# Main edge loop: the last gather step of two blocks per lap moves from the Pool queue to per-row DMAs on the SP and ACT queues, with new counts and a peeled last lap

A Trainium2 kernel in raw Bass, reviewed for correctness before it was run.

## The reference

~~~python
import numpy as np
import jax
import jax.numpy as jnp
def _softmax(x, axis=-1):
    return jax.nn.softmax(x, axis=axis)
def _gelu(x):
    return jax.nn.gelu(x, approximate=True)
def _silu(x):
    return jax.nn.silu(x)
def _sigmoid(x):
    return jax.nn.sigmoid(x)
def _layernorm(x, axis=-1, eps=1e-05):
    m = jnp.mean(x, axis=axis, keepdims=True)
    v = jnp.var(x, axis=axis, keepdims=True)
    return (x - m) / jnp.sqrt(v + eps)
def _scatter_add(tgt, idx, src, axis=0):
    return tgt.at[idx].add(src)
def _segment_sum(src, seg, n):
    return jax.ops.segment_sum(src, seg, n)
kernel_name = 'mk_gnn_preln_d1_gnn_r8_49c34e'
def setup_inputs(seed: int=0):
    np.random.seed(seed)
    _w = jnp.asarray
    def _rec_inputs():
        import jax
        import jax.numpy as jnp
        _gk = jax.random.key(seed)
        x = -0.000202 + 1 * jax.random.normal(jax.random.fold_in(_gk, 1), (12500, 128), jnp.float32)
        _s = jax.random.randint(jax.random.fold_in(_gk, 2), (200000,), 0, 12500, jnp.int32)
        _d = jax.random.randint(jax.random.fold_in(_gk, 3), (200000,), 0, 12500, jnp.int32)
        _loop = jnp.arange(12500, dtype=jnp.int32)
        src = jnp.concatenate([_s, _d, _loop])
        dst = jnp.concatenate([_d, _s, _loop])
        _o = jnp.argsort(dst, stable=True)
        src = src[_o]
        dst = dst[_o]
        edge_attr_64 = 0.000155561 + 1.00019 * jax.random.normal(jax.random.fold_in(_gk, 11), (412500, 64), jnp.float32)
        return (x, src, dst, edge_attr_64)
    x, src, dst, edge_attr_64 = _rec_inputs()
    def _L0_gnn_setup():
        import jax, jax.numpy as jnp
        import numpy as np
        N_NODES, N_EDGES = (6250, 75000)
        NODE_DIM, EDGE_DIM = (128, 64)
        H, HD = (4, 32)
        key = jax.random.key(seed)
        k = jax.random.split(key, 6)
        node_features = jax.random.normal(k[0], (N_NODES, NODE_DIM), jnp.float32)
        edge_indices = jax.random.randint(k[1], (2, N_EDGES), 0, N_NODES, jnp.int32)
        edge_features = jax.random.normal(k[2], (N_EDGES, EDGE_DIM), jnp.float32)
        W_node = jax.random.normal(k[3], (H * HD, NODE_DIM), jnp.float32) / np.sqrt(NODE_DIM).astype(np.float32)
        W_edge = jax.random.normal(k[4], (H * HD, EDGE_DIM), jnp.float32) / np.sqrt(EDGE_DIM).astype(np.float32)
        a = jax.random.normal(k[5], (H, 3 * HD), jnp.float32)
        return {'node_features': node_features, 'edge_indices': edge_indices, 'edge_features': edge_features, 'W_node': W_node, 'W_edge': W_edge, 'a': a}
    _L0_gnn_all = _L0_gnn_setup()
    _L0_gnn_in = {k: v for k, v in _L0_gnn_all.items() if k in ('W_node', 'W_edge', 'a')}
    del _L0_gnn_all
    return {'x': x, 'src': src, 'dst': dst, 'edge_attr_64': edge_attr_64, 'L0_gnn_W_node': _L0_gnn_in['W_node'], 'L0_gnn_W_edge': _L0_gnn_in['W_edge'], 'L0_gnn_a': _L0_gnn_in['a']}
def reference(x, src, dst, edge_attr_64, L0_gnn_W_node, L0_gnn_W_edge, L0_gnn_a):
    import jax
    import jax.numpy as jnp
    def _L0_gnn_ref(node_features, edge_indices, edge_features, W_node, W_edge, a):
        import jax, jax.numpy as jnp
        import numpy as np
        N_NODES, N_EDGES = (6250, 75000)
        NODE_DIM, EDGE_DIM = (128, 64)
        H, HD = (4, 32)
        num_nodes = node_features.shape[0]
        num_edges = edge_indices.shape[1]
        h = (node_features @ W_node.T).reshape(num_nodes, H, HD)
        e = (edge_features @ W_edge.T).reshape(num_edges, H, HD)
        src, tgt = (edge_indices[0], edge_indices[1])
        h_src = h[src]
        h_tgt = h[tgt]
        att_in = jnp.concatenate([h_src, h_tgt, e], axis=-1)
        att = jnp.sum(att_in * a, axis=-1)
        att = jnp.where(att > 0, att, 0.2 * att)
        m = jnp.maximum(jax.ops.segment_max(att, tgt, num_segments=num_nodes), 0.0)
        ex = jnp.exp(att - m[tgt])
        ones = jnp.ones((num_edges,), node_features.dtype)
        deg = jax.ops.segment_sum(ones, tgt, num_segments=num_nodes)
        denom = jax.ops.segment_sum(ex, tgt, num_segments=num_nodes) + (num_edges - deg)[:, None] * jnp.exp(-m)
        w = ex / denom[tgt]
        h_prime = jax.ops.segment_sum(w[:, :, None] * h_src, tgt, num_segments=num_nodes)
        return h_prime.reshape(num_nodes, H * HD)
    edge_index = jnp.stack([src, dst])
    h = jnp.maximum(_layernorm(x, axis=-1), 0.0)
    x = x + _L0_gnn_ref(h, edge_index, edge_attr_64, L0_gnn_W_node, L0_gnn_W_edge, L0_gnn_a)
    return x
_drawn_inputs = setup_inputs
def setup_inputs(seed=0):
    import zlib
    import numpy as np
    out = dict(_drawn_inputs(seed))
    spreads = {}
    factors = {}
    for name, (base, spread) in spreads.items():
        noise = np.random.default_rng([zlib.crc32(name.encode()), seed]).standard_normal(out[name].shape)
        drawn = base * np.exp(spread * noise) if base else spread * noise
        out[name] = jnp.asarray(drawn.astype(out[name].dtype))
    for name, factor in factors.items():
        out[name] = (out[name] * factor).astype(out[name].dtype)
    return out
~~~

## The kernel before

This version passed the check below.

Parts that the change does not touch are left out, as marked.

~~~python
import concourse.bass as bass
from concourse import mybir
from contextlib import ExitStack
P = 128
N = 12500
E = 412500
D = 128
H = 4
HD = 32
K = 64
W = 98
NP = P * W
T = 3224
KB = 13
BLOCKS = T // KB
PAIRS2 = BLOCKS // 2
SLOTS = 4
HB = HD + 1
VAL = H * HB
ROW = VAL + H
COL = KB + 1
CL = 512
CE = P * T // CL
SENTINEL = 16000
BIG = 2.0 ** 126
EPS = 1e-5
NG = 7
STEPS = W // NG
UN = 8
ITERS = BLOCKS // UN
RING = 8
PIECES = 8
PT = T // PIECES
def graph_attention_kernel(nc, x, x_t, src, dstf, dst16, lasts, ends, first, ea, w_node, w_node_t, a_blk, we2,
                           ident_c, centre_c, cols_c, out):
    fp32, bf16, i32, i16 = mybir.dt.float32, mybir.dt.bfloat16, mybir.dt.int32, mybir.dt.int16
    ALU = mybir.AluOpType
    ACT = mybir.ActivationFunctionType
    ds = bass.ds
    rows = nc.dram_tensor("rows_scratch", [NP, ROW], fp32).ap()
    tnode_d = nc.dram_tensor("tnode_scratch", [NP, H], fp32).ap()
    rest_d = nc.dram_tensor("rest_scratch", [NP, 1], fp32).ap()
    tdst_d = nc.dram_tensor("tdst_scratch", [P * T + NP, H], fp32).ap()
    state_d = nc.dram_tensor("state_scratch", [P * T + 1, ROW], fp32).ap()
    ctx = ExitStack()
    with ctx:
        def sb(name, shape, dt):
            return ctx.enter_context(nc.sbuf_tensor(name, shape, dt))
        def ps(name, cols):
            return ctx.enter_context(nc.psum_tensor(name, [P, cols], fp32))
        def sem(name):
            return ctx.enter_context(nc.semaphore(name))
        big = sb("big", [P, T * H], fp32)
        td = big[:, :].rearrange("p (t h) -> p t h", h=H)
        hT = big[:, 0:NP]
        xr = big[:, 0:NP].rearrange("p (w d) -> p w d", d=D)
        idx = sb("idx", [P, 2, SLOTS * KB], i32)
        slots = sb("slots", [P, SLOTS * KB, ROW], fp32)
        V = sb("V", [P, 2, ROW * COL], fp32)
        R = sb("R", [P, 2, KB, ROW], fp32)
        eab = sb("eab", [P, 2, KB * P], fp32)
        pen = sb("pen", [P, BLOCKS, H, COL], bf16)
        pen_a = sb("pen_a", [P, T], bf16)
        att = sb("att", [P, H * COL], fp32)
        z = sb("z", [P, H * KB], fp32)
        z2 = sb("z2", [P, H * KB], fp32)
        dm = sb("dm", [P, H * KB], fp32)
        D1 = sb("D1", [P, 2, H * KB], fp32)
        D2 = sb("D2", [P, 2, H * COL], fp32)
        w_att = sb("w_att", [P, 2 * H], fp32)
        w_ext = sb("w_ext", [P, D + 2 * H], fp32)
        w_raw = sb("w_raw", [P, D], fp32)
        we_raw = sb("we_raw", [P, 2 * K], fp32)
        a_sb = sb("a_sb", [P, 3 * H], fp32)
        ident = sb("ident", [P, P], fp32)
        centre = sb("centre", [P, P], fp32)
        cols = sb("cols", [P, W + 4], fp32)
        last_b = sb("last_b", [P, CL], fp32)
        half_n = sb("half_n", [P, W + 1], fp32)
        sgn = sb("sgn", [P, W + 1], fp32)
        chunk_i = sb("chunk_i", [P, W + 1], i32)
        within = sb("within", [P, W + 1], fp32)
        cnt = sb("cnt", [P, W + 1], fp32)
        deg = sb("deg", [P, W], fp32)
        none_f = sb("none_f", [P, W], fp32)
        pick = sb("pick", [P, W], fp32)
        put_i = sb("put_i", [P, W], i32)
        get_i = sb("get_i", [P, W], i32)
        rest = sb("rest", [P, W], fp32)
        tnode = sb("tnode", [P, W, H], fp32)
# ... lines 91 to 96 left out
        ends_s = sb("ends_s", [P, 4], fp32)
        first_i = sb("first_i", [P, 1], i32)
        t_first = sb("t_first", [P, H], fp32)
        x_first = sb("x_first", [P, D], fp32)
        rest_first = sb("rest_first", [P, 1], fp32)
        s_first = sb("s_first", [P, ROW], fp32)
        flag = sb("flag", [P, 8], fp32)
        fe_i = sb("fe_i", [P, 1], i32)
        fix_i = sb("fix_i", [P, 1], i32)
        assert UN % (2 * SLOTS) == 0 and BLOCKS % UN == 0 and T % PIECES == 0
        slot_flat = slots[:, :, :].rearrange("p a b -> p (a b)")
        sq = [slot_flat[:, k * NG * P:(k + 1) * NG * P] for k in range(2)]
        row_t = [slot_flat[:, 2 * NG * P + k * NG * ROW:2 * NG * P + (k + 1) * NG * ROW].rearrange("p (w r) -> p w r", r=ROW)
# ... lines 110 to 114 left out
        junk = pen[:, :, :, :].rearrange("p a b c -> p (a b c)")
        junk_a = [junk[:, k * CL:(k + 1) * CL] for k in range(9)]
        junk_v = [junk[:, 9 * CL + k * CE:9 * CL + (k + 1) * CE] for k in range(RING)]
        junk_w = V[:, 1, :].bitcast(bf16)[:, 0:T]
        A = ps("A", 2048)
        ps_ae = [ps("ae0", 512), ps("ae1", 512)]
        ps_w = ps("wexp", 512)
        ps_x = ps("extra", 512)
        a_all = A[:, 0:VAL * COL]
        w_exp = [ps_w[:, 0:H * KB], ps_x[:, 0:H * KB]]
        var_p = [ps_x[:, 0:W // 2], ps_w[:, 0:W // 2]]
        centred = [A[:, k * 1024:k * 1024 + NG * P] for k in range(2)]
        WE = D + 2 * H
        proj = [(0, 3, ps_ae[0]), (3, 6, ps_ae[1]), (6, 7, ps_w)]
        loaded_x = [sem(f"loaded_x{k}") for k in range(STEPS)]
        loaded_w, loaded_ends, loaded_dst, loaded_lasts = (
            sem("loaded_w"), sem("loaded_ends"), sem("loaded_dst"), sem("loaded_lasts"))
        filled, tdst_filled, zeroed, zero_stored = sem("filled"), sem("tdst_filled"), sem("zeroed"), sem("zero_stored")
        half_done, w_done, w_copied, consts = sem("half_done"), sem("w_done"), sem("w_copied"), sem("consts")
        centre_done, squared, var_done, var_copied, std_done, projected, rows_ready = (
            sem("centre_done"), sem("squared"), sem("var_done"), sem("var_copied"), sem("std_done"),
            sem("projected"), sem("rows_ready"))
        rows_stored = [sem(f"rows_stored{k}") for k in range(2)]
        chunk_ready, chunk_dma, chunk_used = sem("chunk_ready"), [sem(f"chunk_dma{k}") for k in range(RING)], sem("chunk_used")
        put_ready, tnode_stored, scattered, rest_ready, rest_stored = (
            sem("put_ready"), sem("tnode_stored"), sem("scattered"), sem("rest_ready"), sem("rest_stored"))
        pen_a_done, pen_set, pen_done, first_dma, flags_done = (
            sem("pen_a_done"), sem("pen_set"), sem("pen_done"), sem("first_dma"), sem("flags_done"))
        td_dma = [sem(f"td_dma{k}") for k in range(PIECES)]
        idx_dma = [sem(f"idx_dma{k}") for k in range(2)]
        ea_dma = [sem(f"ea_dma{k}") for k in range(2)]
        gather_dma = [sem(f"gather_dma{k}") for k in range(SLOTS)]
        store_dma = [sem(f"store_dma{k}") for k in range(2)]
        ae_done, logits_done, d_ready, w_ready, a_ready, val_done, scanned, copied = (
            sem("ae_done"), sem("logits_done"), sem("d_ready"), sem("w_ready"), sem("a_ready"), sem("val_done"),
            sem("scanned"), sem("copied"))
        end_packed, end_t, mf_done, fac_done, sf_done, end_back, fix_gather, fix_max, fix_exp, fix_ready, fix_dma = (
            sem("end_packed"), sem("end_t"), sem("mf_done"), sem("fac_done"), sem("sf_done"), sem("end_back"),
            sem("fix_gather"), sem("fix_max"), sem("fix_exp"), sem("fix_ready"), sem("fix_dma"))
        get_dma = [sem(f"get_dma{k}") for k in range(STEPS)]
        slots_taken = sem("slots_taken")
        em_done, group_done, stored = sem("em_done"), sem("group_done"), sem("stored")
        x_again = [sem(f"x_again{k}") for k in range(STEPS // 2)]
        block = ctx.enter_context(nc.Block())
        def after(eng, s, v):
            if not (isinstance(v, int) and v <= 0):
                eng.wait_ge(s, v)
        def loop(eng, body):
            for q in range(UN):
                body(0, q)
            with eng.Fori(1, ITERS) as it:
                for q in range(UN):
                    body(it, q)
        EB = ITERS * UN
        hk = lambda a: a.rearrange("p (h t) -> p h t", h=H)
        vcols = lambda k: V[:, k, :].rearrange("p (c t) -> p c t", t=COL)
        mcols = lambda k: V[:, k, VAL * COL:ROW * COL]
        def tail_views():
            f = {}
            o = 0
            def take(n, parts=P):
                nonlocal o
                a = v_tail[0:parts, o:o + n]
                o += n
                return a
            f["pk"], f["pm"] = take(VAL), take(VAL)
            f["pw"], f["mk"] = take(P), take(P)
            f["mf"], f["e1"], f["e2"], f["sf"] = take(P + 1), take(P), take(P), take(P + 1)
            f["nm"] = take(P)
            assert o <= ROW * COL
            r0 = R[:, 0, :, :].rearrange("p a b -> p (a b)")
            q = 0
            def more(n, parts=P):
                nonlocal q
                a = r0[0:parts, q:q + n]
                q += n
                return a
            f["mf4"], f["g1"], f["g2"], f["sf4"] = more(P + 1, H), more(P, H), more(P, H), more(P + 1, H)
            f["cf"] = more(ROW)
            f["fx"] = more(3 * H)
            f["em"] = [more(NG * H).rearrange("p (w h) -> p w h", h=H) for _ in range(2)]
            f["tmp"] = more(VAL)
            f["den"] = more(H)
            f["dg"] = more(NG * H)
            assert q <= KB * ROW
            return f
        @block.sync
        def _(sp):
            sp.dma_start(last_b[:, :], lasts.broadcast_to([P, CL])).then_inc(loaded_lasts, 16)
            sp.dma_start(cols[:, :], cols_c).then_inc(loaded_lasts, 16)
            for a, b in ((w_raw, w_node), (we_raw, we2), (a_sb, a_blk), (centre, centre_c), (ident, ident_c)):
                sp.dma_start(a[:, :], b).then_inc(loaded_w, 16)
            sp.dma_start(w_ext[:, 0:D], w_node_t).then_inc(loaded_w, 16)
            for g in range(STEPS):
                sp.dma_start(hT[:, g * NG * P:(g + 1) * NG * P], x_t[:, g * NG * P:(g + 1) * NG * P]).then_inc(loaded_x[g], 16)
            sp.dma_start(dst_s, dstf).then_inc(loaded_dst, 16)
            sp.dma_start(ends_s[:, :], ends).then_inc(loaded_ends, 16)
            sp.dma_start(first_i[:, :], first).then_inc(loaded_ends, 16)
            sp.wait_ge(zeroed, 1)
            sp.dma_start(state_d[P * T:P * T + 1, :], zero_row[:, :]).then_inc(zero_stored, 16)
            td_rows = tdst_d[0:P * T, :].rearrange("(p t) h -> p (t h)", p=P)
            sp.dma_start(idx[:, 0, :], src[:, 0:SLOTS * KB]).then_inc(idx_dma[0], 16)
            sp.wait_ge(filled, 1)
            for k in range(H):
                sp.wait_ge(centre_done, 8 + k)
                sp.dma_start(td_rows[:, k * T:(k + 1) * T], fill).then_inc(tdst_filled, 16)
            for g in range(STEPS):
                sp.wait_ge(rows_ready, g + 1)
                sp.dma_start(rows.rearrange("(p w) r -> p w r", p=P)[:, g * NG:(g + 1) * NG, :], row_t[g % 2]).then_inc(rows_stored[g % 2], 16)
                if g == 6:
                    sp.wait_ge(tdst_filled, 64)
                    for d in range(2):
                        sp.dma_start(eab[:, d, :], ea[d * P:(d + 1) * P, :]).then_inc(ea_dma[d], 16)
            sp.dma_start(tnode_d.rearrange("(p w) h -> p (w h)", p=P), tnode[:, :, :].rearrange("p w h -> p (w h)")).then_inc(tnode_stored, 16)
            sp.wait_ge(rest_ready, 1)
            sp.dma_start(rest_d.rearrange("(p w) a -> p (w a)", p=P), rest[:, :]).then_inc(rest_stored, 16)
            sp.wait_ge(scattered, 16 * W)
            for k in range(PIECES):
                a, b = k * PT * H, (k + 1) * PT * H
                sp.dma_start(big[:, a:b], td_rows[:, a:b]).then_inc(td_dma[k], 16)
            state_rows = state_d[0:P * T, :].rearrange("(p t) r -> p (t r)", p=P)
            def store(b, k):
                sp.wait_ge(copied, b + 1)
                sp.dma_start(state_rows[:, ds(b * (KB * ROW), KB * ROW)], R[:, k, :, :].rearrange("p t r -> p (t r)")).then_inc(store_dma[k], 16)
            def body(it, q):
                i = it * UN + q
                if q % SLOTS == 0:
                    j = it * 2 + q // SLOTS
                    after(sp, gather_dma[SLOTS - 1], j * (16 * KB))
                    sp.dma_start(idx[:, 1 - q // SLOTS, :], src[:, ds(j * (SLOTS * KB) + SLOTS * KB, SLOTS * KB)]).then_inc(idx_dma[1 - q // SLOTS], 16)
                if q % 2 == 0:
                    d = it * (UN // 2) + q // 2
                    sp.wait_ge(ae_done, d + 1)
                    sp.dma_start(eab[:, q // 2 % 2, :], ea[ds(d * P + 2 * P, P), :]).then_inc(ea_dma[q // 2 % 2], 16)
                if not (isinstance(i, int) and i == 0):
                    store(i - 1, 1 - q % 2)
            loop(sp, body)
            store(EB - 1, 1)
            sp.wait_ge(d_ready, EB)
            for m in range(STEPS // 2):
                a, b = m * 2 * NG, (m + 1) * 2 * NG
                sp.dma_start(xr[:, a:b, :], x.rearrange("(p w) d -> p w d", p=P)[:, a:b, :]).then_inc(x_again[m], 16)
            o = out[0:NP, :].rearrange("(p w) d -> p w d", p=P)
            for g in range(STEPS):
                sp.wait_ge(group_done, g + 1)
                sp.dma_start(o[:, g * NG:(g + 1) * NG, :], xr[:, g * NG:(g + 1) * NG, :]).then_inc(stored, 16)
            sp.wait_ge(stored, 16 * STEPS)
            sp.wait_ge(fix_dma, 16)
        @block.gpsimd
        def _(pool):
            def gather(buf, table, index, done):
                pool.indirect_dma_start(buf, None, table, bass.IndirectOffsetOnAxis(ap=index, axis=0)).then_inc(done, 16)
            def scatter(table, index, buf, done):
                pool.indirect_dma_start(table, bass.IndirectOffsetOnAxis(ap=index, axis=0), buf, None).then_inc(done, 16)
            nc.gpsimd.memset(minus_half[:, :], -0.5)
            pool.drain()
            pool.wait_ge(loaded_lasts, 32)
            nc.gpsimd.tensor_tensor(half_n[:, :], cols[:, 0:W + 1], minus_half[:, 0:1].broadcast_to([P, W + 1]), ALU.add).then_inc(half_done, 1)
            for k in range(W + 1):
                if k % 9 == 0:
                    pool.wait_ge(chunk_ready, k // 9 + 1)
                if k >= RING:
                    pool.wait_ge(chunk_used, k - RING + 1)
                gather(ring[:, k % RING, :], dst16[:, :], chunk_i[:, k:k + 1], chunk_dma[k % RING])
            pool.wait_ge(tdst_filled, 64)
            pool.wait_ge(put_ready, 1)
            for g in range(STEPS):
                pool.wait_ge(rows_ready, g + 1)
                for n in range(NG):
                    k = g * NG + n
                    scatter(tdst_d[:, :], put_i[:, k:k + 1], tnode[:, k, :], scattered)
            pool.wait_ge(loaded_ends, 32)
            pool.wait_ge(tnode_stored, 16)
            gather(t_first[:, :], tnode_d[:, :], first_i[:, 0:1], first_dma)
            for k in range(2):
                pool.wait_ge(rows_stored[k], 16 * (STEPS // 2))
            def body(it, q):
                s = q % SLOTS
                if s == 0:
                    pool.wait_ge(idx_dma[q // SLOTS], it * 16 + 16)
                after(pool, val_done, it * UN + q - SLOTS + 1)
                pool.sem_inc(slots_taken, 1)
                for j in range(KB):
                    gather(slots[:, s * KB + j, :], rows[:, :], idx[:, q // SLOTS, s * KB + j:s * KB + j + 1], gather_dma[s])
            loop(pool, body)
            pool.wait_ge(rest_stored, 16)
            gather(x_first[:, :], x[:, :], first_i[:, 0:1], first_dma)
            gather(rest_first[:, :], rest_d[:, :], first_i[:, 0:1], first_dma)
            pool.wait_ge(flags_done, 1)
            pool.wait_ge(zero_stored, 16)
            for k in range(2):
                pool.wait_ge(store_dma[k], 16 * (BLOCKS // 2))
            pool.wait_ge(val_done, BLOCKS)
            gather(s_first[:, :], state_d[:, :], fe_i[:, 0:1], fix_gather)
            for g in range(STEPS):
                if g >= 7:
                    pool.wait_ge(group_done, g - 6)
                for n in range(NG):
                    k = g * NG + n
                    gather(slots[:, k % 49, :], state_d[:, :], get_i[:, k:k + 1], get_dma[g])
            pool.wait_ge(fix_ready, 1)
            pool.wait_ge(stored, 16 * STEPS)
            scatter(out[:, :], fix_i[:, 0:1], x_first[:, :], fix_dma)
        @block.scalar
        def _(act):
            act.wait_ge(half_done, 1)
            act.wait_ge(loaded_lasts, 32)
            def count_chunks(m):
                for k in range(9 * m, 9 * m + 9):
                    nc.scalar.activation(junk_a[k % 9], last_b[:, :], ACT.Sign, bias=half_n[:, k:k + 1], scale=-1.0, accum_out=sgn[:, k:k + 1])
                act.drain()
                nc.scalar.activation(chunk_i[:, 9 * m:9 * m + 9], sgn[:, 9 * m:9 * m + 9], ACT.Copy, bias=CL / 2.0, scale=0.5).then_inc(chunk_ready, 1)
            def copy_weights():
                act.wait_ge(w_done, 1)
                act.wait_ge(consts, 1)
                nc.scalar.copy(w_ext[:, D:D + 2 * H], ps_x[:, 128:128 + 2 * H])
                nc.scalar.copy(w_att[0:K, 0:H], ps_x[0:K, 256:256 + H])
                nc.scalar.copy(w_att[K:2 * K, H:2 * H], ps_x[K:2 * K, 256:256 + H]).then_inc(w_copied, 1)
            def node_step(g):
                act.wait_ge(centre_done, g + 1)
                after(act, var_done, g - 1)
                nc.scalar.activation(sq[g % 2], centred[g % 2], ACT.Square)
                nc.scalar.activation(hT[:, g * NG * P:(g + 1) * NG * P], centred[g % 2], ACT.Relu).then_inc(squared, 1)
            def deviation(part):
                a, b = part * W // 2, (part + 1) * W // 2
                act.wait_ge(var_copied, part + 1)
                nc.scalar.activation(std[:, a:b], var_s[:, a:b], ACT.Sqrt).then_inc(std_done, 1)
            count_chunks(0)
            copy_weights()
            for g in range(STEPS):
                node_step(g)
                if g < 10:
                    count_chunks(g + 1)
            deviation(0)
            deviation(1)
            act.wait_ge(pen_a_done, 1)
            act.wait_ge(pen_set, 1)
            for h in range(H):
                last = nc.scalar.activation(pen[:, :, h, 1:COL], pen_a[:, :].rearrange("p (b t) -> p b t", t=KB), ACT.Relu)
            last.then_inc(pen_done, 1)
            def body(it, q):
                i = it * UN + q
                v = q % 2
                act.wait_ge(d_ready, i + 1)
                after(act, val_done, i - 1)
                nc.scalar.activation(w_exp[v], D1[:, v, :], ACT.Exp).then_inc(w_ready, 1)
                after(act, scanned, i)
                nc.scalar.activation(a_all.rearrange("p (h v t) -> p h v t", h=H, v=HB),
                                     D2[:, v, :].rearrange("p (h a t) -> p h a t", h=H, a=1).broadcast_to([P, H, HB, COL]),
                                     ACT.Exp).then_inc(a_ready, 1)
                if not (isinstance(i, int) and i == 0):
                    copy_state(i - 1, 1 - v, it, q)
            def copy_state(b, k, it, q):
                if isinstance(b, int):
                    after(act, store_dma[k], 16 * (b // 2))
                else:
                    after(act, store_dma[k], it * (8 * UN) + 16 * ((q - 1) // 2))
                nc.scalar.copy(R[:, k, :, :], vcols(k)[:, :, 1:COL].rearrange("p c t -> p t c")).then_inc(copied, 1)
            loop(act, body)
            act.wait_ge(scanned, EB)
            copy_state(EB - 1, 1, 0, 0)
            act.wait_ge(mf_done, 1)
            f = tail_views()
            nc.scalar.activation(f["e1"], f["e1"], ACT.Exp)
            nc.scalar.activation(f["e2"], f["e2"], ACT.Exp)
            nc.scalar.activation(f["g1"], f["g1"], ACT.Exp)
            nc.scalar.activation(f["g2"], f["g2"], ACT.Exp).then_inc(fac_done, 1)
            act.wait_ge(fix_max, 1)
            nc.scalar.activation(f["fx"], f["fx"], ACT.Exp).then_inc(fix_exp, 1)
            for g in range(STEPS):
                act.wait_ge(get_dma[g], 16 * NG)
                after(act, group_done, g - 1)
                k = g * NG % 49
                nc.scalar.activation(f["em"][g % 2], slots[:, k:k + NG, VAL:ROW], ACT.Exp, scale=-1.0).then_inc(em_done, 1)
        @block.vector
        def _(dve):
            nc.vector.memset(fill, -BIG)
            nc.vector.memset(zero_row[:, :], 0.0)
            nc.vector.memset(ones[:, :], 1.0)
            nc.vector.memset(w_att[:, :], 0.0)
            nc.vector.memset(D2[:, :, :], -BIG)
            nc.vector.memset(att[:, :], 0.0)
            for k in range(2):
                nc.vector.memset(row_t[k], 1.0)
            dve.drain().then_inc(filled, 1)
            dve.sem_inc(zeroed, 1)
            dve.sem_inc(consts, 1)
            def count_within(k):
                dve.wait_ge(chunk_dma[k % RING], 16 * (k // RING + 1))
# ... lines 404 to 409 left out
            def project_copy(g):
                dve.wait_ge(projected, g + 1)
                after(dve, rows_stored[g % 2], 16 * (g // 2))
                for a, b, bank in proj:
                    v = bank[:, 0:(b - a) * WE].rearrange("p (w r) -> p w r", r=WE)
# ... lines 415 to 468 left out
            dve.drain()
            for g in range(STEPS):
                project_copy(g)
            nc.vector.memset(pen[:, :, :, 0:1], -BIG).then_inc(pen_set, 1)
# ... lines 473 to 479 left out
            nc.vector.tensor_tensor(flag[:, 5:6], flag[:, 1:2], flag[:, 2:3], ALU.mult)
            nc.vector.scalar_tensor_tensor(fe_i[:, :], flag[:, 4:5], -1.0, cols[:, W + 1:W + 2], ALU.add, ALU.add)
            dve.drain()
            nc.vector.tensor_scalar(flag[:, 5:6], flag[:, 5:6], -1.0, 1.0, ALU.mult, ALU.add)
            nc.vector.tensor_tensor(flag[:, 7:8], ends_s[:, 1:2], cols[:, W + 2:W + 3], ALU.subtract)
            dve.drain()
            nc.vector.tensor_tensor(flag[:, 6:7], flag[:, 0:1], flag[:, 5:6], ALU.mult)
            dve.drain()
            nc.vector.tensor_tensor(flag[:, 7:8], flag[:, 7:8], flag[:, 6:7], ALU.mult)
            dve.drain()
            nc.vector.tensor_tensor(fix_i[:, :], flag[:, 7:8], cols[:, W + 2:W + 3], ALU.add).then_inc(flags_done, 1)
            def targets(k):
                dve.wait_ge(td_dma[k], 16)
                a, b = k * PT, (k + 1) * PT
                if k == 0:
                    dve.wait_ge(first_dma, 16)
                    nc.vector.tensor_copy(td[:, 0, :], t_first[:, :])
                    dve.drain()
                for h in range(H):
                    nc.vector.tensor_tensor_scan(td[:, a:b, h], pen_a[:, a:b], td[:, a:b, h],
                                                 td[:, a - 1, h:h + 1] if k else -BIG, ALU.min, ALU.max)
            def logits(it, q):
                i = it * UN + q
                v = q % 2
                s = q % SLOTS
                dve.wait_ge(gather_dma[s], it * (32 * KB) + 16 * KB * (q // SLOTS + 1))
                nc.vector.tensor_tensor(hk(z[:, :]), slots[:, s * KB:(s + 1) * KB, VAL:ROW].rearrange("p t h -> p h t"),
                                        td[:, ds(i * KB, KB), :].rearrange("p t h -> p h t"), ALU.add)
                dve.drain()
                if v == 0:
                    dve.wait_ge(ae_done, it * (UN // 2) + q // 2 + 1)
                nc.vector.tensor_tensor(hk(z2[:, :]), hk(z[:, :]),
                                        ps_ae[q // 2 % 2][:, v * H * KB:(v + 1) * H * KB].rearrange("p (t h) -> p h t", h=H),
                                        ALU.add).then_inc(logits_done, 1)
                dve.drain()
                nc.vector.scalar_tensor_tensor(hk(att[:, :])[:, :, 1:COL], hk(z2[:, :]), 0.2, hk(z2[:, :]), ALU.mult, ALU.max)
                dve.drain()
                after(dve, copied, i - 1)
                nc.vector.tensor_tensor_scan(mcols(v), pen[:, ds(i, 1), :, :].rearrange("p a h t -> p (a h t)"), att[:, :], 0.0, ALU.min, ALU.max)
                dve.drain()
                after(dve, a_ready, i - 1)
                nc.vector.tensor_tensor(hk(D1[:, v, :]), hk(att[:, :])[:, :, 1:COL], hk(mcols(v))[:, :, 1:COL], ALU.subtract)
                nc.vector.tensor_tensor(hk(dm[:, :]), hk(mcols(v))[:, :, 0:KB], hk(mcols(v))[:, :, 1:COL], ALU.subtract)
                nc.vector.tensor_copy(hk(att[:, :])[:, :, 0:1], hk(mcols(v))[:, :, KB:COL])
                dve.drain()
                nc.vector.scalar_tensor_tensor(hk(D2[:, v, :])[:, :, 1:COL], pen[:, ds(i, 1), :, 1:COL].rearrange("p a h t -> p (a h) t"),
                                               -BIG, hk(dm[:, :]), ALU.add, ALU.add)
                dve.drain().then_inc(d_ready, 1)
            def sums(b, k, s, fresh):
                dve.wait_ge(w_ready, b + 1)
                v4 = vcols(k)[:, 0:VAL, :].rearrange("p (h v) t -> p h v t", h=H)
                nc.vector.tensor_tensor(v4[:, :, :, 1:COL],
                                        slots[:, s * KB:(s + 1) * KB, 0:VAL].rearrange("p t (h v) -> p h v t", h=H),
                                        w_exp[k].rearrange("p (h a t) -> p h a t", h=H, a=1).broadcast_to([P, H, HB, KB]),
                                        ALU.mult).then_inc(val_done, 1)
                if fresh:
                    nc.vector.memset(vcols(k)[:, 0:VAL, 0:1], 0.0)
                else:
                    nc.vector.tensor_copy(vcols(k)[:, 0:VAL, 0:1], vcols(1 - k)[:, 0:VAL, KB:COL])
                dve.drain()
# ... lines 540 to 543 left out
            dve.drain()
            def body(it, q):
                first_block = isinstance(it, int) and q == 0
                logits(it, q)
                if isinstance(it, int) and q < PIECES - 1:
                    targets(q + 1)
                if not first_block:
                    sums(it * UN + q - 1, 1 - q % 2, (q - 1) % SLOTS, isinstance(it, int) and q == 1)
            loop(dve, body)
            dve.drain()
            sums(EB - 1, 1, SLOTS - 1, False)
            dve.drain()
            f = tail_views()
            endc = vcols(1)[:, :, KB:COL].rearrange("p c a -> p (c a)")
            hv = lambda a: a.rearrange("p (h v) -> p h v", h=H)
            wide = lambda a, n: a.rearrange("p (h b) -> p h b", b=1).broadcast_to([P, H, n])
            dve.wait_ge(copied, EB - 1)
            nc.vector.tensor_copy(hv(f["pk"][:, 0:D]), hv(endc[:, 0:VAL])[:, :, 0:HD])
            nc.vector.tensor_copy(f["pk"][:, D:VAL].rearrange("p (h b) -> p h b", b=1), hv(endc[:, 0:VAL])[:, :, HD:HB])
            nc.vector.tensor_copy(hv(f["pm"][:, 0:D]), wide(endc[:, VAL:ROW], HD))
            nc.vector.tensor_copy(f["pm"][:, D:VAL], endc[:, VAL:ROW])
            nc.vector.tensor_copy(f["pw"], flag[:, 3:4].broadcast_to([P, P]))
            dve.wait_ge(store_dma[0], 16 * (BLOCKS // 2))
            nc.vector.memset(f["mf"], 0.0)
            nc.vector.memset(f["mf4"], 0.0)
# ... lines 569 to 575 left out
            dve.drain()
            nc.vector.tensor_tensor_scan(f["mf"][:, 1:P + 1], f["mk"], pm_t, 0.0, ALU.min, ALU.max)
            nc.vector.tensor_tensor_scan(f["mf4"][:, 1:P + 1], f["mk"][0:H, :], pm4, 0.0, ALU.min, ALU.max)
            dve.drain()
            nc.vector.tensor_tensor(f["e1"], f["mf"][:, 0:P], f["mf"][:, 1:P + 1], ALU.subtract)
# ... lines 581 to 625 left out
            dg = f["dg"].rearrange("p (w h) -> p w h", h=H)
            for g in range(STEPS):
                k = g * NG % 49
                rows_g = slots[:, k:k + NG, 0:VAL].rearrange("p w (h v) -> p w h v", h=H)
                dve.wait_ge(em_done, g + 1)
                nc.vector.tensor_tensor(dg, f["em"][g % 2], rest[:, g * NG:(g + 1) * NG].rearrange("p (w b) -> p w b", b=1).broadcast_to([P, NG, H]), ALU.mult)
# ... lines 632 to 645 left out
        def _(pe):
# ... lines 647 to 651 left out
            def centring(g):
                pe.wait_ge(loaded_x[g], 16)
                after(pe, squared, g - 1)
                for a, b in ((0, 512), (512, NG * P)):
                    last = mm(centred[g % 2][:, a:b], centre[:, :], hT[:, g * NG * P + a:g * NG * P + b], start=True, stop=True)
                last.then_inc(centre_done, 1)
            centring(0)
            pe.wait_ge(w_copied, 1)
            for g in range(STEPS):
                if g + 1 < STEPS:
                    centring(g + 1)
                pe.wait_ge(squared, g + 1)
# ... lines 664 to 666 left out
            pe.wait_ge(var_copied, 2)
            for g in range(STEPS):
                after(pe, rows_ready, g)
                for a, b, bank in proj:
                    for n in range(a, b):
                        last = mm(bank[:, (n - a) * WE:(n - a + 1) * WE], hT[:, (g * NG + n) * P:(g * NG + n + 1) * P], w_ext[:, :],
                                  start=True, stop=True)
                last.then_inc(projected, 1)
            pe.wait_ge(rows_ready, STEPS)
            def body(it, q):
                if q % 2 == 0:
                    k = q // 2 % 2
                    pe.wait_ge(ea_dma[k], it * 32 + 16 * (q // 4 + 1))
                    after(pe, logits_done, it * UN + q - 2)
                    for n in range(KB):
                        last = mm(ps_ae[k][:, n * 2 * H:(n + 1) * 2 * H], eab[:, k, n * P:(n + 1) * P], w_att[:, :], start=True, stop=True)
                    last.then_inc(ae_done, 1)
            loop(pe, body)
            f = tail_views()
            pe.wait_ge(end_packed, 1)
# ... lines 687 to 695 left out
def kernel(**inputs):
    import numpy as _np
    import concourse.bacc as _bacc
    from concourse import mybir as _mybir
    from concourse.bass_utils import run_bass_kernel_spmd as _run
    x = _np.asarray(inputs["x"])
    src = _np.asarray(inputs["src"])
    dst = _np.asarray(inputs["dst"])
    ea = _np.asarray(inputs["edge_attr_64"])
    w_node = _np.asarray(inputs["L0_gnn_W_node"])
    w_edge = _np.asarray(inputs["L0_gnn_W_edge"])
    att = _np.asarray(inputs["L0_gnn_a"])
    f4 = _np.float32
    xp = _np.zeros((NP, D), f4)
    xp[:N] = x
    xt = xp.reshape(P, W, D).transpose(2, 1, 0).reshape(D, NP)
    srcp = _np.zeros(P * T, _np.int32)
    srcp[:E] = src
    dstp = _np.full(P * T, SENTINEL, _np.int32)
    dstp[:E] = dst
    dst2 = dstp.reshape(P, T)
    dst512 = dstp.reshape(CL, CE)
    ends = _np.full((P, 4), -1.0, f4)
    ends[1:, 0] = dst2[:-1, -1]
    ends[:, 1] = dst2[:, 0]
    ends[:, 2] = dst2[:, -1]
    ends[:-1, 3] = dst2[1:, 0]
    eap = _np.zeros((P * T, K), f4)
    eap[:E] = ea
    eat = eap.reshape(P, PAIRS2, KB, 2, K).transpose(1, 3, 4, 2, 0).reshape(PAIRS2 * P, KB * P)
    eat = _np.concatenate([eat, _np.zeros((2 * P, KB * P), f4)])
    a_blk = _np.zeros((P, 3 * H), f4)
    for h in range(H):
        for k in range(3):
            a_blk[h * HD:(h + 1) * HD, k * H + h] = att[h, k * HD:(k + 1) * HD]
    cols = _np.zeros((P, W + 4), f4)
    cols[:, :W + 1] = _np.arange(P)[:, None] * W + _np.arange(W + 1)[None, :]
    cols[:, W + 1] = _np.arange(P) * T
    cols[:, W + 2] = NP + _np.arange(P)
    given = {
        "x": xp, "x_t": xt, "src": _np.concatenate([srcp.reshape(P, T), _np.zeros((P, SLOTS * KB), _np.int32)], axis=1), "dstf": dst2.astype(f4), "dst16": dst512.astype(_np.int16),
        "lasts": dst512[:, -1].astype(f4).reshape(1, CL), "ends": ends, "first": dst2[:, 0:1], "ea": eat,
        "w_node": w_node, "w_node_t": w_node.T, "a_blk": a_blk, "we2": _np.concatenate([w_edge, w_edge], axis=1),
        "ident": _np.eye(P, dtype=f4), "centre": (_np.eye(P) - 1.0 / P).astype(f4), "cols": cols,
    }
    nc = _bacc.Bacc("TRN2", target_bir_lowering=False, num_devices=1)
    arrays, args = {}, []
    for name, a in given.items():
        a = _np.ascontiguousarray(a)
        arrays[f"in_{name}_dram"] = a
        args.append(nc.dram_tensor(f"in_{name}_dram", a.shape, _mybir.dt.from_np(a.dtype), kind="ExternalInput").ap())
    args.append(nc.dram_tensor("out_0_dram", (NP + P, D), _mybir.dt.float32, kind="ExternalOutput").ap())
    graph_attention_kernel(nc, *args)
    r = _run(nc, [arrays], core_ids=[0])
    return r.results[0]["out_0_dram"][:N]
~~~

## The change

The Pool queue issues 13 indirect gathers per block and limits the main loop. For blocks 3 and 7 of each lap of eight, the change leaves 12 gathers on Pool. The 128 rows of the thirteenth step are fetched by direct DMAs from SP and ACT, with row numbers loaded into registers from a small `sidx` tile. The row fetches are spread over three blocks each through `SINGLE_JOBS`, with one semaphore per job and engine, and the last lap is peeled so that fetches past the end can be dropped.

~~~diff
--- before.py
+++ after.py
@@ -28,11 +28,13 @@
 STEPS = W // NG
 UN = 8
 ITERS = BLOCKS // UN
 RING = 8
+SINGLES = (3, 7)
+SINGLE_JOBS = {0: [(0, 0, 25, 19)], 1: [(0, 44, 25, 19)], 2: [(0, 88, 23, 17)], 4: [(1, 0, 25, 19)], 5: [(1, 44, 25, 19)], 6: [(1, 88, 23, 17)]}
 PIECES = 8
 PT = T // PIECES
-def graph_attention_kernel(nc, x, x_t, src, dstf, dst16, lasts, ends, first, ea, w_node, w_node_t, a_blk, we2,
+def graph_attention_kernel(nc, x, x_t, src, dstf, dst16, lasts, ends, first, single, ea, w_node, w_node_t, a_blk, we2,
                            ident_c, centre_c, cols_c, out):
     fp32, bf16, i32, i16 = mybir.dt.float32, mybir.dt.bfloat16, mybir.dt.int32, mybir.dt.int16
     ALU = mybir.AluOpType
     ACT = mybir.ActivationFunctionType
@@ -54,8 +56,9 @@
         td = big[:, :].rearrange("p (t h) -> p t h", h=H)
         hT = big[:, 0:NP]
         xr = big[:, 0:NP].rearrange("p (w d) -> p w d", d=D)
         idx = sb("idx", [P, 2, SLOTS * KB], i32)
+        sidx = sb("sidx", [1, len(SINGLES), P], i32)
         slots = sb("slots", [P, SLOTS * KB, ROW], fp32)
         V = sb("V", [P, 2, ROW * COL], fp32)
         R = sb("R", [P, 2, KB, ROW], fp32)
         eab = sb("eab", [P, 2, KB * P], fp32)
@@ -143,8 +146,12 @@
         td_dma = [sem(f"td_dma{k}") for k in range(PIECES)]
         idx_dma = [sem(f"idx_dma{k}") for k in range(2)]
         ea_dma = [sem(f"ea_dma{k}") for k in range(2)]
         gather_dma = [sem(f"gather_dma{k}") for k in range(SLOTS)]
+        sidx_dma = [sem(f"sidx_dma{k}") for k in range(len(SINGLES))]
+        row_dma = {(k, m, e): sem(f"row_dma_{e}{k}_{m}") for k, jobs in SINGLE_JOBS.items() for m, _, _, _ in jobs
+                   for e in ("sp", "act")}
+        sidx_taken, single_turn = sem("sidx_taken"), sem("single_turn")
         store_dma = [sem(f"store_dma{k}") for k in range(2)]
         ae_done, logits_done, d_ready, w_ready, a_ready, val_done, scanned, copied = (
             sem("ae_done"), sem("logits_done"), sem("d_ready"), sem("w_ready"), sem("a_ready"), sem("val_done"),
             sem("scanned"), sem("copied"))
@@ -158,14 +165,42 @@
         block = ctx.enter_context(nc.Block())
         def after(eng, s, v):
             if not (isinstance(v, int) and v <= 0):
                 eng.wait_ge(s, v)
+        def by_single(i):
+            return (i % UN in SINGLES or (i and i + UN in [a + i - i % UN for a in SINGLES])) and i > 0
+        def pool_steps(i):
+            return KB - 1 if by_single(i) else KB
+        def gathered(it, q):
+            s = q % SLOTS
+            lap = sum(pool_steps(UN + b) for b in range(UN) if b % SLOTS == s)
+            done = sum(pool_steps(b) for b in range(q + 1) if b % SLOTS == s)
+            if isinstance(it, int) and it == 0:
+                return 16 * done
+            one = sum(pool_steps(UN + b) for b in range(q + 1) if b % SLOTS == s)
+            zero = sum(pool_steps(b) for b in range(UN) if b % SLOTS == s)
+            return it * (16 * lap) + 16 * (zero + one - lap)
+        def single_rows(eng, m, p0, n, done):
+            slot = SINGLES[m] % SLOTS
+            for a in range(p0, p0 + n, 16):
+                b = min(a + 16, p0 + n)
+                _, at = nc.values_load_multi_w_load_instructions(
+                    sidx[0:1, m, a:b], engines=(eng.engine,), min_val=0, max_val=NP - 1,
+                    skip_runtime_bounds_check_because="node numbers of the input")
+                for j in range(b - a):
+                    eng.dma_start(slots[a + j:a + j + 1, slot * KB + KB - 1, :], rows[ds(at[j], 1), :]).then_inc(done, 16)
+        def late(it, m, q):
+            return isinstance(it, int) and (it + (1 if SINGLES[m] <= q else 0)) * UN + SINGLES[m] >= EB
+        def single_lap(it, m, q):
+            return it + (1 if SINGLES[m] <= q else 0)
         def loop(eng, body):
             for q in range(UN):
                 body(0, q)
-            with eng.Fori(1, ITERS) as it:
+            with eng.Fori(1, ITERS - 1) as it:
                 for q in range(UN):
                     body(it, q)
+            for q in range(UN):
+                body(ITERS - 1, q)
         EB = ITERS * UN
         hk = lambda a: a.rearrange("p (h t) -> p h t", h=H)
         vcols = lambda k: V[:, k, :].rearrange("p (c t) -> p c t", t=COL)
         mcols = lambda k: V[:, k, VAL * COL:ROW * COL]
@@ -213,8 +248,10 @@
             sp.wait_ge(zeroed, 1)
             sp.dma_start(state_d[P * T:P * T + 1, :], zero_row[:, :]).then_inc(zero_stored, 16)
             td_rows = tdst_d[0:P * T, :].rearrange("(p t) h -> p (t h)", p=P)
             sp.dma_start(idx[:, 0, :], src[:, 0:SLOTS * KB]).then_inc(idx_dma[0], 16)
+            for m in range(len(SINGLES)):
+                sp.dma_start(sidx[:, m, :], single[:, m * P:(m + 1) * P]).then_inc(sidx_dma[m], 16)
             sp.wait_ge(filled, 1)
             for k in range(H):
                 sp.wait_ge(centre_done, 8 + k)
                 sp.dma_start(td_rows[:, k * T:(k + 1) * T], fill).then_inc(tdst_filled, 16)
@@ -231,8 +268,17 @@
             sp.wait_ge(scattered, 16 * W)
             for k in range(PIECES):
                 a, b = k * PT * H, (k + 1) * PT * H
                 sp.dma_start(big[:, a:b], td_rows[:, a:b]).then_inc(td_dma[k], 16)
+            for k in range(2):
+                sp.wait_ge(rows_stored[k], 16 * (STEPS // 2))
+            for m in range(len(SINGLES)):
+                sp.wait_ge(sidx_dma[m], 16)
+            sp.sem_inc(single_turn, 1)
+            for q in range(UN):
+                for m, p0, n, _ in SINGLE_JOBS.get(q, ()):
+                    if SINGLES[m] <= q:
+                        single_rows(sp, m, p0, n, row_dma[q, m, "sp"])
             state_rows = state_d[0:P * T, :].rearrange("(p t) r -> p (t r)", p=P)
             def store(b, k):
                 sp.wait_ge(copied, b + 1)
                 sp.dma_start(state_rows[:, ds(b * (KB * ROW), KB * ROW)], R[:, k, :, :].rearrange("p t r -> p (t r)")).then_inc(store_dma[k], 16)
@@ -247,8 +293,21 @@
                     sp.wait_ge(ae_done, d + 1)
                     sp.dma_start(eab[:, q // 2 % 2, :], ea[ds(d * P + 2 * P, P), :]).then_inc(ea_dma[q // 2 % 2], 16)
                 if not (isinstance(i, int) and i == 0):
                     store(i - 1, 1 - q % 2)
+                for m, p0, n, _ in SINGLE_JOBS.get(q, ()):
+                    if not late(it, m, q):
+                        lap = single_lap(it, m, q)
+                        sp.wait_ge(sidx_dma[m], lap * 16 + 16)
+                        after(sp, val_done, lap * UN + SINGLES[m] - SLOTS + 1)
+                        sp.sem_inc(single_turn, 1)
+                        single_rows(sp, m, p0, n, row_dma[q, m, "sp"])
+                for m, a in enumerate(SINGLES):
+                    if q == a % UN:
+                        lap = it + 1 if a < UN else it
+                        if not (isinstance(it, int) and (lap * UN + a >= EB or lap == 0)):
+                            after(sp, sidx_taken, lap * len(SINGLES) - len(SINGLES) + m + 1)
+                            sp.dma_start(sidx[:, m, :], single[:, ds(lap * (len(SINGLES) * P) + m * P, P)]).then_inc(sidx_dma[m], 16)
             loop(sp, body)
             store(EB - 1, 1)
             sp.wait_ge(d_ready, EB)
             for m in range(STEPS // 2):
@@ -293,9 +352,10 @@
                 if s == 0:
                     pool.wait_ge(idx_dma[q // SLOTS], it * 16 + 16)
                 after(pool, val_done, it * UN + q - SLOTS + 1)
                 pool.sem_inc(slots_taken, 1)
-                for j in range(KB):
+                i = it * UN + q
+                for j in range(pool_steps(i if isinstance(i, int) else UN + q)):
                     gather(slots[:, s * KB + j, :], rows[:, :], idx[:, q // SLOTS, s * KB + j:s * KB + j + 1], gather_dma[s])
             loop(pool, body)
             pool.wait_ge(rest_stored, 16)
             gather(x_first[:, :], x[:, :], first_i[:, 0:1], first_dma)
@@ -363,14 +423,32 @@
                                      D2[:, v, :].rearrange("p (h a t) -> p h a t", h=H, a=1).broadcast_to([P, H, HB, COL]),
                                      ACT.Exp).then_inc(a_ready, 1)
                 if not (isinstance(i, int) and i == 0):
                     copy_state(i - 1, 1 - v, it, q)
+                for m, p0, n_sp, n in SINGLE_JOBS.get(q, ()):
+                    if not late(it, m, q):
+                        lap = single_lap(it, m, q)
+                        act.wait_ge(sidx_dma[m], lap * 16 + 16)
+                        after(act, val_done, lap * UN + SINGLES[m] - SLOTS + 1)
+                        act.sem_inc(single_turn, 1)
+                        single_rows(act, m, p0 + n_sp, n, row_dma[q, m, "act"])
+                        if p0 + n_sp + n == P:
+                            act.sem_inc(sidx_taken, 1)
             def copy_state(b, k, it, q):
                 if isinstance(b, int):
                     after(act, store_dma[k], 16 * (b // 2))
                 else:
                     after(act, store_dma[k], it * (8 * UN) + 16 * ((q - 1) // 2))
                 nc.scalar.copy(R[:, k, :, :], vcols(k)[:, :, 1:COL].rearrange("p c t -> p t c")).then_inc(copied, 1)
+            for k in range(2):
+                act.wait_ge(rows_stored[k], 16 * (STEPS // 2))
+            for m in range(len(SINGLES)):
+                act.wait_ge(sidx_dma[m], 16)
+            act.sem_inc(single_turn, 1)
+            for q in range(UN):
+                for m, p0, n_sp, n in SINGLE_JOBS.get(q, ()):
+                    if SINGLES[m] <= q:
+                        single_rows(act, m, p0 + n_sp, n, row_dma[q, m, "act"])
             loop(act, body)
             act.wait_ge(scanned, EB)
             copy_state(EB - 1, 1, 0, 0)
             act.wait_ge(mf_done, 1)
@@ -501,9 +579,16 @@
             def logits(it, q):
                 i = it * UN + q
                 v = q % 2
                 s = q % SLOTS
-                dve.wait_ge(gather_dma[s], it * (32 * KB) + 16 * KB * (q // SLOTS + 1))
+                dve.wait_ge(gather_dma[s], gathered(it, q))
+                if by_single(i if isinstance(i, int) else UN + q):
+                    for k, jobs in SINGLE_JOBS.items():
+                        for m, _, n_sp, n_act in jobs:
+                            if SINGLES[m] % UN == q:
+                                lap = it if SINGLES[m] < UN else it - 1
+                                dve.wait_ge(row_dma[k, m, "sp"], lap * (16 * n_sp) + 16 * n_sp)
+                                dve.wait_ge(row_dma[k, m, "act"], lap * (16 * n_act) + 16 * n_act)
                 nc.vector.tensor_tensor(hk(z[:, :]), slots[:, s * KB:(s + 1) * KB, VAL:ROW].rearrange("p t h -> p h t"),
                                         td[:, ds(i * KB, KB), :].rearrange("p t h -> p h t"), ALU.add)
                 dve.drain()
                 if v == 0:
@@ -719,8 +804,15 @@
     ends[1:, 0] = dst2[:-1, -1]
     ends[:, 1] = dst2[:, 0]
     ends[:, 2] = dst2[:, -1]
     ends[:-1, 3] = dst2[1:, 0]
+    last_step = srcp.reshape(P, BLOCKS, KB)[:, :, KB - 1]
+    single = _np.zeros((ITERS + 1, len(SINGLES), P), _np.int32)
+    for it in range(ITERS):
+        for m, a in enumerate(SINGLES):
+            if it * UN + a < BLOCKS:
+                single[it, m] = last_step[:, it * UN + a]
+    single = single.reshape(1, -1)
     eap = _np.zeros((P * T, K), f4)
     eap[:E] = ea
     eat = eap.reshape(P, PAIRS2, KB, 2, K).transpose(1, 3, 4, 2, 0).reshape(PAIRS2 * P, KB * P)
     eat = _np.concatenate([eat, _np.zeros((2 * P, KB * P), f4)])
@@ -733,9 +825,9 @@
     cols[:, W + 1] = _np.arange(P) * T
     cols[:, W + 2] = NP + _np.arange(P)
     given = {
         "x": xp, "x_t": xt, "src": _np.concatenate([srcp.reshape(P, T), _np.zeros((P, SLOTS * KB), _np.int32)], axis=1), "dstf": dst2.astype(f4), "dst16": dst512.astype(_np.int16),
-        "lasts": dst512[:, -1].astype(f4).reshape(1, CL), "ends": ends, "first": dst2[:, 0:1], "ea": eat,
+        "lasts": dst512[:, -1].astype(f4).reshape(1, CL), "ends": ends, "first": dst2[:, 0:1], "single": single, "ea": eat,
         "w_node": w_node, "w_node_t": w_node.T, "a_blk": a_blk, "we2": _np.concatenate([w_edge, w_edge], axis=1),
         "ident": _np.eye(P, dtype=f4), "centre": (_np.eye(P) - 1.0 / P).astype(f4), "cols": cols,
     }
     nc = _bacc.Bacc("TRN2", target_bir_lowering=False, num_devices=1)
~~~

## The check

The check is the build for the chip, then a run in the instruction-level simulator with its race detector on. The run must end, and the outputs must be finite and agree with the reference within bounds. The ways it can end:

A. it passes
B. a data race: two accesses to the same memory (SBUF, PSUM or DRAM) that nothing orders, a PSUM bank conflict among them
C. a semaphore race: a wait that different increments can meet, or an increment or clear that is not ordered with a wait and can change what the wait sees
D. deadlock or hang: instructions wait on each other for ever, whether the build finds the cycle, the simulator stops, or the run times out
E. NaN or inf turns up in an output or on the way
F. wrong values: finite, but they differ from the reference by more than the check allows
G. a read of memory that was never written or still holds another tile's data, or an access out of bounds
H. the build refuses the kernel: no space, an operand or instruction that the hardware rules do not allow, or a check of the builder such as low-precision accumulation
I. the chip stops the program with an error

## The review, before the run

**Counts on `gather_dma[3]` (least trust).** Both single blocks use slot 3, since 3 % 4 = 7 % 4 = 3. `pool_steps` is 12 for them, so each slot-3 block adds 12·16 = 192. The row DMAs increment `row_dma`, not `gather_dma`. DVE was adapted: `gathered(it, q)` gives it·384 + 192 at q = 3 and it·384 + 384 at q = 7, which is right.

SP has a second wait on this semaphore that the diff does not touch: `after(sp, gather_dma[SLOTS - 1], j * (16 * KB))`. It still expects 208 per group of four blocks.
- j = 1 needs 208, but block 3 supplies only 192. SP therefore waits until a gather of block 7 lands. Block 7 needs index group 1, loaded at j = 0, and `val_done` ≥ 4, so it can proceed.
- j = 12 needs 2496 = 13·192. Block 51 supplies the thirteenth share and its indices are loaded, so it just passes.
- j = 13 (it = 6, q = 4) needs 2704. Groups 0 to 13 give at most 14·192 = 2688. The next increment comes from block 59, whose indices are group 14. SP loads group 14 in the statement right after this wait.
- Pool stops at block 56 on `pool.wait_ge(idx_dma[q // SLOTS], it * 16 + 16)`, needing 128, while SP holds the load. Neither can move.

From j = 1 to j = 11 the threshold falls inside a batch of 12 gathers in flight on one semaphore. At j = 1 any one of block 7's gathers could meet it. The Trainium skill's DMA page says completion is not FIFO and asks for one semaphore per in-flight slot. A strict checker could report this before the stall. The data stay safe: block 7's gathers are issued only after block 3 was consumed.

**Peeled last lap.** `loop` now calls `body(ITERS - 1, q)` with a Python int, but the DVE body uses `isinstance(it, int)` to mean lap 0.
- `first_block = isinstance(it, int) and q == 0` skips `sums(239, ...)`.
- The `fresh` argument at q = 1 clears the running sums at block 240.
- `val_done` ends at 247, so `pool.wait_ge(val_done, BLOCKS)` could never be met. ACT's `after(act, scanned, i)` at i = 240 also lacks its increment.
- `targets(1..7)` run again. With min/max fill over already filled `td` this repeats the same values.

This is a second, independent hang with wrong carries behind it, but it comes later than j = 13.

**Checked and found safe.**
- Row split: 25+19, 25+19 and 23+17 cover partitions 0 to 127 once. `row_dma` waits are full per-lap counts, and all of a block's jobs are issued before it.
- Slot reuse: `val_done` ≥ lap·8 + SINGLES[m] − 3 covers the previous slot-3 block. Pool writes columns 39 to 50 and the row DMAs write column 51.
- First use: SP and ACT both wait for all `rows_stored` before reading `rows`.
- `sidx` reuse: SP waits `sidx_taken` ≥ 2(lap−1) + m + 1. ACT increments it after its last register load, and SP's own loads come earlier in program order.
- `single`: 32 laps of 2·128 numbers with the right `last_step` values. The last load is skipped at lap 31.
- `src` padding covers group 62, and `ea` padding covers the two extra pairs.
- Tail: `x_again` waits `d_ready` ≥ 248, after the last read or rewrite of `td`.
- Space: `sidx` adds 1 KiB per partition, and the visible semaphores total about 133 of the 256 on the core, of which some are reserved.
- Build: 16 values per register load is the only open question.

Chances: A 1%, B 3%, C 24%, D 63%, E 1%, F 2%, G 1%, H 4%, I 1%.

Forecast: D

## The result

The version failed with a semaphore race.

~~~text
SemaphoreRace: SP (I-676) waits for semaphore $170 gather_dma3 >= 208, which can be met by Pool (I-4566) (incremented it to 208) and also by Pool (I-4599) (incremented it to 384): on hardware the wait may pass after either.
~~~

## The repair

A later version passed the same check. Against the failing version:

~~~diff
--- before.py
+++ after.py
@@ -280,19 +280,22 @@
                         single_rows(sp, m, p0, n, row_dma[q, m, "sp"])
             state_rows = state_d[0:P * T, :].rearrange("(p t) r -> p (t r)", p=P)
             def store(b, k):
                 sp.wait_ge(copied, b + 1)
                 sp.dma_start(state_rows[:, ds(b * (KB * ROW), KB * ROW)], R[:, k, :, :].rearrange("p t r -> p (t r)")).then_inc(store_dma[k], 16)
             def body(it, q):
                 i = it * UN + q
                 if q % SLOTS == 0:
                     j = it * 2 + q // SLOTS
-                    after(sp, gather_dma[SLOTS - 1], j * (16 * KB))
+                    if q:
+                        sp.wait_ge(gather_dma[SLOTS - 1], gathered(it, SLOTS - 1))
+                    elif not (isinstance(it, int) and it == 0):
+                        sp.wait_ge(gather_dma[SLOTS - 1], gathered(it - 1, UN - 1))
                     sp.dma_start(idx[:, 1 - q // SLOTS, :], src[:, ds(j * (SLOTS * KB) + SLOTS * KB, SLOTS * KB)]).then_inc(idx_dma[1 - q // SLOTS], 16)
                 if q % 2 == 0:
                     d = it * (UN // 2) + q // 2
                     sp.wait_ge(ae_done, d + 1)
                     sp.dma_start(eab[:, q // 2 % 2, :], ea[ds(d * P + 2 * P, P), :]).then_inc(ea_dma[q // 2 % 2], 16)
                 if not (isinstance(i, int) and i == 0):
                     store(i - 1, 1 - q % 2)
                 for m, p0, n, _ in SINGLE_JOBS.get(q, ()):
                     if not late(it, m, q):
@@ -622,24 +625,24 @@
                 else:
                     nc.vector.tensor_copy(vcols(k)[:, 0:VAL, 0:1], vcols(1 - k)[:, 0:VAL, KB:COL])
                 dve.drain()
                 dve.wait_ge(a_ready, b + 1)
                 nc.vector.tensor_tensor_scan(V[:, k, 0:VAL * COL], a_all, V[:, k, 0:VAL * COL], 0.0, ALU.mult, ALU.add).then_inc(scanned, 1)
             dve.wait_ge(pen_done, 1)
             targets(0)
             dve.drain()
             def body(it, q):
-                first_block = isinstance(it, int) and q == 0
+                first_block = isinstance(it, int) and it == 0 and q == 0
                 logits(it, q)
-                if isinstance(it, int) and q < PIECES - 1:
+                if isinstance(it, int) and it == 0 and q < PIECES - 1:
                     targets(q + 1)
                 if not first_block:
-                    sums(it * UN + q - 1, 1 - q % 2, (q - 1) % SLOTS, isinstance(it, int) and q == 1)
+                    sums(it * UN + q - 1, 1 - q % 2, (q - 1) % SLOTS, isinstance(it, int) and it == 0 and q == 1)
             loop(dve, body)
             dve.drain()
             sums(EB - 1, 1, SLOTS - 1, False)
             dve.drain()
             f = tail_views()
             endc = vcols(1)[:, :, KB:COL].rearrange("p c a -> p (c a)")
             hv = lambda a: a.rearrange("p (h v) -> p h v", h=H)
             wide = lambda a, n: a.rearrange("p (h b) -> p h b", b=1).broadcast_to([P, H, n])
             dve.wait_ge(copied, EB - 1)
~~~

## Which parts matter

Each of these was run through the same check:

- only the part of the repair at lines 289 to 289 (from `after(sp, gather_dma[SLOTS - 1], j * (16 * KB))`) of the failing version: deadlocked ("DeadlockException: Deadlock detected! / simulate(): machine quiescent with 8 timeline(s) still parked — deadlock: /   core 0 I-10464: parked on SemWait { wait: SyncWait { sync_type: semaphore, id: 166, ant_name: Some("ea_dma1"), wait_mode: sem_ge_imm, wait_value: Some(992), wait_reg: None }, receive_overhead_ns: 12 }")
- only the part of the repair at lines 631 to 636 (from `first_block = isinstance(it, int) and q == 0`) of the failing version: failed with a semaphore race, as before

## Why

**The count.** The fault is a line of the SP body that the change left alone: `after(sp, gather_dma[SLOTS - 1], j * (16 * KB))`. It expects each slot-3 block to add 13·16 = 208 to `gather_dma[3]`. Blocks 3 and 7 of every lap use slot 3, and `pool_steps` now gives them 12 gathers, so each adds 192. The thirteenth row set goes to `row_dma` instead.

**The message.** At it = 0, q = 4, j is 1 and SP waits for 208. Block 3 leaves the count at 192. The thirteenth increment, to 208, is the first gather of block 7. The twenty-fourth, to 384, is its twelfth. These are the two values the tool names, for I-4566 and I-4599.

The twelve gathers of block 7 can be in flight together on one semaphore, and no wait stands between them. Increments of any of them can help to meet the wait. Before the change, 208 was the full count of block 3, and no gather of block 7 could help to reach it. Pool issues those only after `val_done` reaches 4, which follows DVE's wait on block 3.

**The repair of this line.** At q = 4 SP now waits for `gathered(it, SLOTS - 1)`, which is it·384 + 192. At q = 0 it waits for `gathered(it - 1, UN - 1)`, which is it·384. Both are full totals of finished slot-3 blocks, and the next block's gathers are issued only after DVE consumed the last. One set of increments can meet each wait, so this is a cure.

It also removes a stall further on. At j = 13 the old line needs 2704, while groups 0 to 13 give 14·192 = 2688. The next increment needs index group 14, which SP loads just after that wait. That stall is not run: the race stops the check first.

**The second fault.** With only line 289 repaired, the kernel deadlocks. The peeled lap calls `body(ITERS - 1, q)` with a Python int, and the DVE body takes any int for lap 0. In code order at it = 30:
- DVE, q = 0: `first_block` is true, so `sums(239, ...)` is skipped and `scanned` stays at 239.
- DVE, q = 1: `logits` increments `logits_done`, then waits for `copied` ≥ 240. The next `scanned` increment, in `sums(240, ...)`, comes later in that body.
- ACT, q = 0: it waits for `scanned` ≥ 240. The `copy_state` that brings `copied` to 240 comes later in that body.
- SP, q = 0: `store(239, 1)` waits for `copied` ≥ 240. Its load of edge pair 123 comes later, at q = 2.
- PE, q = 6: it waits for `ea_dma[1]` ≥ 30·32 + 32 = 992, which only that load can complete.

So DVE and ACT wait for each other, SP waits for ACT, and PE waits for SP. The 992 is the printed wait. `it == 0` in the `first_block` line lets `sums(239, ...)` run and breaks the cycle.

**What the runs decide.** Lines 631 to 636 alone leave the race as it was, so they have nothing to do with the reported message. Both parts are needed to pass.

The runs do not separate the three edits within 631 to 636. By the code, the `fresh` argument would clear the running sums at block 240, giving wrong values if reached (not run). Whether repeating `targets` does harm is not settled.

## On a chip

The early pass at j = 1 would do no harm by the code, because any gather of block 7 is issued only after blocks 0 to 3 were consumed, so `idx[:, 0]` is free to be overwritten. The same line would still hang a chip at j = 13, with 2688 increments against a wait for 2704; this rests on counting in the code and is not run. That a later DMA's increments can fill a count on a shared semaphore before an earlier DMA has fully landed is stated by the Trainium skill's page "DMA: Bandwidth & Descriptors".

## The review in hindsight

The review named the cause but chose another letter. It found the untouched line, the 192 against 208, and the right trip: "At j = 1 any one of block 7's gathers could meet it." It even wrote "A strict checker could report this before the stall."

The step that went wrong was ranking the stall at j = 13 above this. That the early pass does no harm ("The data stay safe") is right by the code, but it does not clear the wait: the check runs with the race detector on, and here the race ended it. The ambiguous wait is at it = 0, twelve index groups before the stall, so by the review's own trace C came first.

The second fault was also found, and the partial run confirms a hang in the peeled lap. One detail was off: "`val_done` ends at 247" assumes that DVE runs on to the end. By the code, DVE stops inside `logits` for block 241 on `after(dve, copied, i - 1)`, so `val_done` stays at 239. Following ACT's missing `scanned` increment, which the review lists, one step on to `copied` would have shown this.

## What to carry to other kernels

When a change alters how many increments a block adds to a semaphore, list every wait on that semaphore on every engine and recompute each threshold. A threshold inside a batch of DMAs in flight is a semaphore race even where the data are safe, and it can be reported long before a later shortfall hangs. When a loop's last trip is peeled with a constant index, recheck every test that used "is an int" to mean the first trip.
